# A change to a kernel

A Trainium2 kernel in raw Bass. Each change is traced through the code before it is run; then its result is given, and at the end why.

## The inputs

From the reference program:

~~~python
kernel_name = 'mk_cond_seq_d4_seqx_r4_dba1d1'
~~~

The reference program's inputs, by name, type and shape:

~~~text
x: float32 [16, 256, 256]
cond_1024: float32 [16, 256]
L0_cond_ln_g: float32 [256]
L0_cond_ln_b: float32 [256]
L0_cond_W1: float32 [256, 256]
L0_cond_b1: float32 [256]
L0_cond_W2: float32 [256, 8192]
L0_cond_b2: float32 [8192]
L1_cond_adaln_mamba_w: float32 [256, 768]
L1_cond_adaln_mamba_b: float32 [768]
L1_cond_adaln_mlp_w: float32 [256, 768]
L1_cond_adaln_mlp_b: float32 [768]
L1_cond_mlp_w1: float32 [256, 512]
L1_cond_mlp_w2: float32 [256, 512]
L1_cond_mlp_w3: float32 [512, 256]
L1_cond_fwd_in_w: float32 [256, 1024]
L1_cond_fwd_xproj_w: float32 [512, 640]
L1_cond_fwd_dt_bias: float32 [512]
L1_cond_fwd_A_log: float32 [512, 64]
L1_cond_fwd_D: float32 [512]
L1_cond_fwd_out_w: float32 [512, 256]
L1_cond_bwd_in_w: float32 [256, 1024]
L1_cond_bwd_xproj_w: float32 [512, 640]
L1_cond_bwd_dt_bias: float32 [512]
L1_cond_bwd_A_log: float32 [512, 64]
L1_cond_bwd_D: float32 [512]
L1_cond_bwd_out_w: float32 [512, 256]
L2_cond_W_mod: float32 [256, 1536]
L2_cond_b_mod: float32 [1536]
L2_cond_W_qkv: float32 [256, 3072]
L2_cond_W_out: float32 [1024, 256]
L2_cond_b_out: float32 [256]
L2_cond_W1: float32 [256, 1024]
L2_cond_b1: float32 [1024]
L2_cond_W2: float32 [1024, 256]
L2_cond_b2: float32 [256]
L3_cond_Wqkv: float32 [256, 768]
L3_cond_bqkv: float32 [768]
L3_cond_Wproj: float32 [256, 256]
L3_cond_bproj: float32 [256]
L3_cond_W1: float32 [256, 1024]
L3_cond_b1: float32 [1024]
L3_cond_W2: float32 [1024, 256]
L3_cond_b2: float32 [256]
L3_cond_Wt: float32 [256, 1536]
L3_cond_bt: float32 [1536]
L3_cond_g1: float32 [256]
L3_cond_be1: float32 [256]
L3_cond_g2: float32 [256]
L3_cond_be2: float32 [256]
~~~

## The kernel

This version passes the check below. Parts that the changes do not touch are left out, as marked.

~~~python
import numpy as np
from contextlib import ExitStack
import concourse.bass as bass
from concourse import mybir
F32 = mybir.dt.float32
BF16 = mybir.dt.bfloat16
ALU = mybir.AluOpType
ACT = mybir.ActivationFunctionType
AX = mybir.AxisListType
P = 128
NB, T, D = 16, 256, 256
PAIR = 2
UNITS = NB // PAIR
N = PAIR * T
FC = D // P
RANK = 8
DI = 2 * D
IC = DI // P
S = 64
PARTS = 3
# ... lines 21 to 23 left out
Q = 4
QR = P // Q
# ... lines 26 to 28 left out
PADH = 32
MLP = 1024
VEC = {}
def _columns():
    at = 0
# ... lines 34 to 41 left out
NVEC = _columns()
# ... lines 43 to 46 left out
NMOD = 36
def wait(eng, sem, value):
    if isinstance(value, int) and value <= 0:
        return
    eng.wait_ge(sem, value)
# ... lines 52 to 58 left out
def conditioning(nc, ctx, io, keep, scratch):
    sems = []
    GB = P // 4
    keep["az"] = ctx.enter_context(nc.sbuf_tensor("az", [P, 2 * IC, PARTS, PAIR, PAIR, S], BF16))
    with ExitStack() as c:
        def sb(name, shape, dt=F32):
            return c.enter_context(nc.sbuf_tensor(name, shape, dt))
# ... lines 66 to 70 left out
        ones, ident = sb("c_ones", [P, P]), sb("c_ident", [P, P])
# ... lines 72 to 77 left out
        sq = sb("c_sq", [P, FC, NB])
# ... lines 79 to 93 left out
        ones_set, pad_set, ident_set, mean_mm, xc_done, sq_done, var_mm, rstd_done, xn_done, hn_done = (
            sem(n) for n in ("ones", "pad", "ident", "mean", "xc", "sq", "var", "rstd", "xn", "hn"))
        ln_done, hid_mm, hid_done, sil_done, wa_mm, war_done, wat_mm, bb_mm, bb_done = (
# ... lines 97 to 100 left out
        with nc.Block() as block:
            @block.sync
            def _(sp):
# ... lines 104 to 113 left out
                at = 0
# ... lines 115 to 218 left out
            def _(dve):
# ... lines 220 to 249 left out
                for j in range(2):
                    dve.wait_ge(wat_mm, j + 1)
                    dve.tensor_tensor(
                        wa[:].rearrange("p (g j q) b -> p j g q b", g=4, j=2)[:, j],
                        pw[:, j, :].rearrange("p (q g w) -> p g q w", q=4, w=GB)[:, :, :, 0:NB],
                        vec[:, ba:ba + 32].rearrange("p (g j q) -> p j g q", g=4, j=2)[:, j, :, :, None].to_broadcast(
                            [P, 4, 4, NB]), ALU.add)
                mb = VEC["mod_b"][0]
                for j in range(3):
                    dve.wait_ge(modt_mm, j + 1)
                    dve.tensor_tensor(
                        mod[:].rearrange("p (g j q) b -> p j g q b", g=3, j=3)[:, j],
                        pm[:, j, :].rearrange("p (q g w) -> p g q w", q=4, w=GB)[:, 0:3, :, 0:NB],
                        vec[:, mb:mb + NMOD].rearrange("p (g j q) -> p j g q", g=3, j=3)[:, j, :, :, None].to_broadcast(
                            [P, 3, 4, NB]), ALU.add).then_inc(mod_done, 1)
                dve.wait_ge(mod_done, 3)
                for name in ("m_sc", "p_sc", "a2_sc", "f2_sc", "a3_sc", "f3_sc"):
                    dve.tensor_scalar(mod[:, MOD[name]:MOD[name] + 2, :], mod[:, MOD[name]:MOD[name] + 2, :],
                                      1.0, None, ALU.add).then_inc(one_done, 1)
                dve.wait_ge(one_done, 6)
                k = 0
                for g, be, sc, sh in (("g1", "be1", "a3_sc", "a3_sh"), ("g2", "be2", "f3_sc", "f3_sh")):
                    for ch in range(FC):
                        dve.scalar_tensor_tensor(mod[:, MOD[sh] + ch, :], mod[:, MOD[sc] + ch, :],
                                                 vec[:, VEC[be][0] + ch:VEC[be][0] + ch + 1],
                                                 mod[:, MOD[sh] + ch, :], ALU.mult, ALU.add).then_inc(fold, 1)
                        dve.wait_ge(fold, k + 1)
                        dve.tensor_scalar(mod[:, MOD[sc] + ch, :], mod[:, MOD[sc] + ch, :],
                                          vec[:, VEC[g][0] + ch:VEC[g][0] + ch + 1], None, ALU.mult).then_inc(fold, 1)
                        k += 2
    release(nc, sems)
def prepare(nc, ctx, io, keep, scratch):
    sems = []
    with ExitStack() as c:
        def sb(name, shape, dt=F32):
            return c.enter_context(nc.sbuf_tensor("p_" + name, shape, dt))
# ... lines 286 to 288 left out
        vec, mod, wa = keep["vec"], keep["mod"], keep["wa"]
        ones = sb("ones", [P, P])
# ... lines 291 to 305 stand in the diff
        skip = sb("skip", [P, IC, N])
        pre = sb("pre", [P, IC, N])
        sp_ = sb("soft", [P, IC, N])
        dt_ = sb("dt", [P, IC, N])
        u = sb("u", [P, IC, N])
        dp = sb("dp", [P, IC, PARTS, N], BF16)
# ... lines 312 to 325 stand in the diff
            body(0, True, True)
            with eng.Fori(1, UNITS - 2) as i:
                body(i, True, True)
            body(UNITS - 2, True, False)
# ... lines 330 to 342 stand in the diff
                def reload(i):
                    wait(sp, s["x1_done"], i + 1)
                    load(i + 1)
                def store_gate(i, r):
                    n = 2 * i + r
                    wait(sp, s["sz_done"], IC * n + IC)
                    sp.dma_start(scratch["SZ"][r, i], sz[:]).then_inc(s["sz_out"], 16)
                    wait(sp, s["skip_done"], IC * n + IC)
                    sp.dma_start(scratch["SK"][r, i], skip[:]).then_inc(s["skip_out"], 16)
                def store_bc(i, r):
                    n = 2 * i + r
                    wait(sp, s["cs_done"], 2 * n + 2)
                    sp.dma_start(scratch["C2"][r, i], cs[:]).then_inc(s["cs_out"], 16)
                    wait(sp, s["bz2"], 2 * n + 2)
                    wait(sp, s["bz1"], 2 * n + 2)
                    for j in range(PARTS):
                        for m in range(PARTS):
                            sp.dma_start(scratch["B3"][r, i, m, j].rearrange("b c t f -> t (b c) f"),
                                         bz[:, m].rearrange("t k c s -> t k (c s)")).then_inc(s["bz_out"], 16)
                def store_dt(i, r):
                    wait(sp, s["dp2"], 2 * i + r + 1)
                    for m in range(IC):
                        sp.dma_start(scratch["D3"][r, m, i].rearrange("j b c d t -> d (j b c) t"),
                                     dp[:, m].rearrange("p j (k t) -> p (j k) t", t=TS)).then_inc(s["dp_out"], 16)
                def store_u(i, r):
                    wait(sp, s["up2"], 2 * i + r + 1)
                    for m in range(IC):
                        sp.dma_start(scratch["U3"][r, m, i].rearrange("j b c t d -> t (j b c) d"),
                                     up[:, :, :, m * P:(m + 1) * P].rearrange("p j k d -> p (j k) d")
                                     ).then_inc(s["up_out"], 16)
                load(0)
                for r in range(2):
# ... lines 375 to 382 stand in the diff
                for j in range(PARTS):
                    for m in range(PARTS):
                        for b in range(PAIR):
                            sp.dma_start(scratch["A3"][:, m, j, b].rearrange("n d f -> d n f"),
                                         keep["az"][:, :, m, b].rearrange("p n c s -> p n (c s)")).then_inc(s["a_out"], 16)
                def unit(i, more, reads):
                    if later(i):
                        store_dt(i - 1, 1)
                    store_gate(i, 0)
                    if later(i):
# ... lines 393 to 405 left out
                sp.wait_ge(s["x1_out"], 16 * UNITS)
# ... lines 407 to 413 left out
            def _(pool):
                pool.memset(ident[:], 0.0).then_inc(s["z1"], 1)
# ... lines 416 to 428 stand in the diff
                def low1(i):
# ... lines 430 to 473 stand in the diff
                        for k in range(FC):
                            mm = pe.matmul(g0[:, m, :], in_w[r][:, k, m * P:(m + 1) * P], h[r][:, k, :],
                                           start=(k == 0), stop=(k == FC - 1))
                    mm.then_inc(s["xs_mm"], 1)
                def to_z(i, r, columns):
                    n = 2 * i + r
                    for m in columns:
                        if m >= 2:
                            wait(pe, s["sz_done"], IC * n + m - 1)
                        elif r == 0:
# ... lines 484 to 489 stand in the diff
                            mm = pe.matmul(g1[:, m % 2, :], in_w[r][:, k, DI + m * P:DI + (m + 1) * P], h[r][:, k, :],
                                           start=(k == 0), stop=(k == FC - 1))
                        mm.then_inc(s["z_mm"], 1)
                def to_dt(i, r):
                    wait(pe, s["xs_done"], 2 * i + r + 1)
                    for m in range(IC):
                        for k in range(IC):
                            mm = pe.matmul(g0[:, m, :], xp_w[r][:, k, m * P:(m + 1) * P], xs[r][:, k, :],
                                           start=(k == 0), stop=(k == IC - 1))
                    mm.then_inc(s["dt_mm"], 1)
                def to_bc(i, r):
# ... lines 501 to 524 stand in the diff
                        mm = pe.transpose(g1[:, q % 2, m * P:(m + 1) * P], u[:, m, q * P:(q + 1) * P], ident[:])
                    mm.then_inc(s["ut_mm"], 1)
                pe.wait_ge(s["const"], 2)
                low1(0)
                up1(0)
                low2(0)
                up2(0)
                mean(0)
                var(0)
                pe.wait_ge(s["w_in"], 16 * 8)
# ... lines 535 to 540 stand in the diff
                        turn_u(i - 1, 1, 0)
                        turn_u(i - 1, 1, 1)
                    if more:
                        up1(i + 1)
                    if later(i):
                        turn_u(i - 1, 1, 2)
# ... lines 547 to 555 stand in the diff
                        up2(i + 1)
                    to_z(i, 1, range(2))
# ... lines 558 to 564 left out
                    to_dt(i, 1)
                    turn_u(i, 0, 2)
# ... lines 567 to 582 stand in the diff
                def deviation(i):
                    wait(act, s["var_mm"], i + 1)
                    wait(act, s["xn_done"], i)
                    act.activation(rstd[:], ga[:, 1, :], ACT.Ln, bias=keep["eps"][:]).then_inc(s["ln_done"], 1)
                    wait(act, s["ln_done"], i + 1)
                    act.activation(rstd[:], rstd[:], ACT.Exp, scale=-0.5).then_inc(s["rstd_done"], 1)
                def silu_xs(i, r):
# ... lines 590 to 596 stand in the diff
                    n = 2 * i + r
                    for m in columns:
# ... lines 599 to 602 left out
                        act.activation(sz[:, m, :], g1[:, m % 2, :], ACT.Silu).then_inc(s["sz_done"], 1)
                def softplus(i, r):
                    n = 2 * i + r
                    wait(act, s["pre_done"], IC * n + IC)
                    wait(act, s["dt_done"], n)
                    wait(act, s["up2"], n)
                    act.activation(sp_[:], pre[:], ACT.Abs).then_inc(s["abs_done"], 1)
                    wait(act, s["abs_done"], n + 1)
# ... lines 611 to 626 stand in the diff
                def parts_dt(i, r):
                    n = 2 * i + r
                    wait(act, s["dt_done"], n + 1)
                    wait(act, s["dp_out"], 16 * IC * n)
                    act.copy(dp[:, :, 0, :], dt_[:]).then_inc(s["dp0"], 1)
                    wait(act, s["dres"], n + 1)
                    act.copy(dp[:, :, 1, :], pre[:]).then_inc(s["dp1"], 1)
                def first_u(i, r, q):
# ... lines 635 to 637 left out
                    wait(act, s["ut_mm"], 4 * n + q + 1)
                    act.copy(up[:, 0, q, :], g1[:, q % 2, :]).then_inc(s["up0"], 1)
                def second_u(i, r):
                    n = 2 * i + r
                    wait(act, s["ures"], 4 * n + 4)
                    act.copy(up[:, 1], sp_[:]).then_inc(s["up1"], 1)
                low(0, 1)
                gelu(0)
                low(0, 2)
                square(0)
# ... lines 648 to 653 stand in the diff
                        for q in range(4):
                            first_u(i - 1, 1, q)
                        parts_dt(i - 1, 1)
                    if more:
                        gelu(i + 1)
# ... lines 659 to 664 stand in the diff
                    parts_b(i, 0)
                    silu_xs(i, 1)
# ... lines 667 to 672 left out
                        deviation(i + 1)
                    for q in range(4):
# ... lines 675 to 682 stand in the diff
                second_u(UNITS - 1, 1)
            @block.vector
            def _(dve):
                dve.memset(ones[:], 1.0 / D).then_inc(s["const"], 1)
                def vectors(i):
                    wait(dve, s["low2_mm"], i)
                    wait(dve, s["h_done"], 4 * i)
                    dve.tensor_copy(keep["wab"][:].rearrange("p b q r k -> p b (q r k)"),
                                    wa[:, :, bass.ds(PAIR * i, PAIR)].rearrange("p m b -> p b m")).then_inc(s["vec_b"], 1)
                    dve.tensor_copy(keep["mb"][:], mod[:, :, bass.ds(PAIR * i, PAIR)].rearrange("p m b -> p b m")
                                    ).then_inc(s["vec_b"], 1)
# ... lines 694 to 700 stand in the diff
                    dve.tensor_tensor(xc[:], x1[:], ga[:, 0, None, :].to_broadcast([P, FC, N]),
                                      ALU.subtract).then_inc(s["xc_done"], 1)
                def scale(i):
                    wait(dve, s["rstd_done"], i + 1)
                    dve.tensor_tensor(xc[:], xc[:], rstd[:, None, :].to_broadcast([P, FC, N]),
                                      ALU.mult).then_inc(s["xn_done"], 1)
                    wait(dve, s["xn_done"], i + 1)
                    wait(dve, s["z_mm"], 2 * IC * i)
                    wait(dve, s["vec_b"], 2 * i + 2)
                    for k in range(FC):
                        for b in range(PAIR):
                            dve.tensor_scalar(h[0][:, k, b * T:(b + 1) * T], xc[:, k, b * T:(b + 1) * T],
                                              keep["mb"][:, b, MOD["m_sc"] + k:MOD["m_sc"] + k + 1],
                                              keep["mb"][:, b, MOD["m_sh"] + k:MOD["m_sh"] + k + 1],
                                              ALU.mult, ALU.add).then_inc(s["h_done"], 1)
                    wait(dve, s["h_done"], 4 * i + 4)
                    dve.tensor_copy(h[1][:].rearrange("p c (b t) -> p (c b) t", t=T)[:, :, ::-1],
                                    h[0][:].rearrange("p c (b t) -> p (c b) t", t=T)).then_inc(s["hr_done"], 1)
                def before_softplus(i, r):
                    n = 2 * i + r
                    wait(dve, s["dt_mm"], n + 1)
                    wait(dve, s["dp1"], n)
                    wait(dve, s["dp2"], n)
                    db = VEC[f"dtb{r}"][0]
                    for m in range(IC):
                        dve.tensor_scalar(pre[:, m, :], g0[:, m, :], vec[:, db + m:db + m + 1], None,
                                          ALU.add).then_inc(s["pre_done"], 1)
                def skipped(i, r):
                    n = 2 * i + r
                    wait(dve, s["skip_out"], 16 * n)
                    d0 = VEC[f"D{r}"][0]
                    for m in range(IC):
                        wait(dve, s["sz_done"], IC * n + m + 1)
                        dve.scalar_tensor_tensor(skip[:, m, :], xs[r][:, m, :], vec[:, d0 + m:d0 + m + 1],
                                                 sz[:, m, :], ALU.mult, ALU.mult).then_inc(s["skip_done"], 1)
                def to_dt(i, r):
# ... lines 737 to 743 stand in the diff
                    n = 2 * i + r
                    wait(dve, s["bc_mm"], n + 1)
                    wait(dve, s["cs_out"], 16 * n)
                    for b in range(PAIR):
                        dve.tensor_copy(cs[b * S:(b + 1) * S, :, b],
                                        g1[b * S:(b + 1) * S, 0, b * T:(b + 1) * T]).then_inc(s["cs_done"], 1)
                def remainders_b(i, r):
                    n = 2 * i + r
                    wait(dve, s["bz0"], 2 * n + 2)
                    wait(dve, s["bz1"], 2 * n)
                    wait(dve, s["bz2"], 2 * n)
# ... lines 755 to 761 stand in the diff
                    wait(dve, s["bres_done"], n + 1)
                    for b in range(PAIR):
                        dve.tensor_tensor(bz[:, 2, 2 * b:2 * b + 2, b, :], bres[:, 2 * b:2 * b + 2, :],
                                          bz[:, 1, 2 * b:2 * b + 2, b, :], ALU.subtract).then_inc(s["bz2"], 1)
                def remainders_dt(i, r):
                    n = 2 * i + r
                    wait(dve, s["dp0"], n + 1)
                    wait(dve, s["dt_done"], n + 1)
                    dve.tensor_tensor(pre[:], dt_[:], dp[:, :, 0, :], ALU.subtract).then_inc(s["dres"], 1)
                    wait(dve, s["dp1"], n + 1)
                    wait(dve, s["dres"], n + 1)
                    dve.tensor_tensor(dp[:, :, 2, :], pre[:], dp[:, :, 1, :], ALU.subtract).then_inc(s["dp2"], 1)
                def first_rest_u(i, r):
                    n = 2 * i + r
                    wait(dve, s["dt_done"], n + 1)
                    for q in range(4):
                        wait(dve, s["up0"], 4 * n + q + 1)
                        dve.tensor_tensor(sp_[:, q, :], g1[:, q % 2, :], up[:, 0, q, :], ALU.subtract).then_inc(s["ures"], 1)
                def second_rest_u(i, r):
                    n = 2 * i + r
                    wait(dve, s["up1"], n + 1)
                    wait(dve, s["ures"], 4 * n + 4)
                    dve.tensor_tensor(up[:, 2], sp_[:], up[:, 1], ALU.subtract).then_inc(s["up2"], 1)
                vectors(0)
                dve.memset(bz[:], 0.0).then_inc(s["z2"], 1)
# ... lines 787 to 792 left out
                def unit(i, more, reads):
                    if later(i):
                        first_rest_u(i - 1, 1)
                        remainders_dt(i - 1, 1)
                        second_rest_u(i - 1, 1)
                    before_softplus(i, 0)
                    skipped(i, 0)
                    take_c(i, 0)
                    to_dt(i, 0)
                    remainders_b(i, 0)
                    if more:
                        residual(i + 1)
                    remainders_dt(i, 0)
# ... lines 806 to 810 left out
                    if reads:
                        vectors(i + 2)
                    first_rest_u(i, 0)
                    before_softplus(i, 1)
                    second_rest_u(i, 0)
                    take_c(i, 1)
                    to_dt(i, 1)
                    remainders_b(i, 1)
                units(dve, unit)
                first_rest_u(UNITS - 1, 1)
                remainders_dt(UNITS - 1, 1)
                second_rest_u(UNITS - 1, 1)
    release(nc, sems)
def scan(nc, ctx, io, keep, scratch):
    TB = TS
    NT = T // TB
    FG = 1024 // TB
    STEPS = P // FG
    TQ = TB // Q
    STRIDE = 2
    HALVES = STEPS // STRIDE
    RING = 3
# ... lines 833 to 840 left out
    with ExitStack() as c:
        def sb(name, shape, dt=F32):
            return c.enter_context(nc.sbuf_tensor("s_" + name, shape, dt))
# ... lines 844 to 848 left out
        dl = [sb(f"dl{e}", [P, QR, TB], BF16) for e in range(2)]
        ul = [sb(f"ul{e}", [P, TQ, P], BF16) for e in range(2)]
        al = [sb(f"al{e}", [P, QR, P], BF16) for e in range(HB)]
# ... lines 852 to 856 left out
        ident = sb("ident", [P, P])
# ... lines 858 to 861 left out
        py = [c.enter_context(nc.psum_tensor(f"s_py{e}", [P, 512], F32)) for e in range(2)]
# ... lines 863 to 888 left out
        with nc.Block() as block:
            @block.sync
            def _(sp):
                def of_unit(n):
                    return (n // (IC * UNITS)) * UNITS + n % UNITS
                def rows(tile, q):
# ... lines 895 to 953 left out
            def _(pe):
# ... lines 955 to 1000 left out
                def sequence(n, first, last, z):
                    for e in range(NT):
                        k = NT * n + e
                        more = not (last and e == NT - 1)
                        for j in range(STEPS):
# ... lines 1006 to 1009 left out
                            elif more:
                                to, at = ahead(n, e, 1)
# ... lines 1012 to 1029 left out
            def _(act):
# ... lines 1031 to 1049 left out
                def sequence(n, first, last, z):
                    for e in range(NT):
                        k = NT * n + e
                        for j in range(STEPS):
# ... lines 1054 to 1058 left out
                            at = j // STRIDE
# ... lines 1060 to 1073 left out
            def _(pool):
# ... lines 1075 to 1091 left out
                def carry(n, e, z):
                    k = NT * n + e
                    to, before = (z + e) % HB, (z + e - 1) % HB
                    for g in range(2):
                        rows = slice(P // 2 * g, P // 2 * (g + 1))
# ... lines 1097 to 1110 left out
            def _(dve):
# ... lines 1112 to 1115 left out
                def sequence(n, first, last, z):
                    for e in range(NT):
# ... lines 1118 to 1120 left out
                        for j in range(HALVES):
# ... lines 1122 to 1124 left out
                            rows = slice(STRIDE * FG * j, STRIDE * FG * (j + 1))
# ... lines 1126 to 1130 left out
class Jobs:
# ... lines 1132 to 1146 left out
    def before(self, i, name):
        k = self.names.index(name) - self.ring
        at = i if k >= 0 else i - 1
        return self.reader[k], self.start[self.reader[k]] + at * self.per[self.reader[k]] + self.upto[k]
def finish_scan(nc, ctx, io, keep, scratch):
    sems = []
    with ExitStack() as c:
        def sb(name, shape, dt=F32):
            return c.enter_context(nc.sbuf_tensor("f_" + name, shape, dt))
# ... lines 1156 to 1164 left out
        ones = sb("ones", [P, P])
# ... lines 1166 to 1171 left out
        xc, sq, h, xo = (sb(n, [P, FC, N]) for n in ("xc", "sq", "h", "xo"))
# ... lines 1173 to 1188 left out
        with nc.Block() as block:
# ... lines 1190 to 1315 left out
            def _(dve):
# ... lines 1317 to 1331 left out
                def residual(n, e, m):
# ... lines 1333 to 1336 left out
                    for b in range(PAIR):
                        cols = slice(b * T, (b + 1) * T)
# ... lines 1339 to 1348 left out
                def scale(n, e, last):
# ... lines 1350 to 1354 left out
                    for m in range(FC):
                        for b in range(PAIR):
                            cols = slice(b * T, (b + 1) * T)
# ... lines 1358 to 1360 left out
                def product(i, m):
                    wait(dve, s["back_mm"], back.made(i, f"l{m}"))
                    wait(dve, s["back_a"], back.taken(i, f"g{m}"))
                    dve.tensor_tensor(prod[:, m, :], ps[:, back.bank(f"l{m}"), :], gate[:, m, :], ALU.mult
                                      ).then_inc(s["back_v"], 1)
                def last_residual(i, e, m):
# ... lines 1367 to 1369 left out
                    for b in range(PAIR):
                        cols = slice(b * T, (b + 1) * T)
# ... lines 1372 to 1413 left out
def transformer(nc, ctx, io, keep, scratch, layer, x_from, x_to):
    HR, dh = (DH2, DH2) if layer == 2 else (DH3, DH3)
    HT = P // HR
    MT = H // HT
    VW = H * HR
    HALF = P // 2
# ... lines 1420 to 1428 left out
    RING, SR, TR = 6, 4, 4
# ... lines 1430 to 1433 left out
    with ExitStack() as c:
        def sb(name, shape, dt=F32):
            return c.enter_context(nc.sbuf_tensor(f"t{layer}_" + name, shape, dt))
# ... lines 1437 to 1444 left out
        ones, ident = sb("ones", [P, P]), sb("ident", [P, P])
# ... lines 1446 to 1449 left out
        x1h, q1h, x2h, q2h = (sb(n, [P, N]) for n in ("x1h", "q1h", "x2h", "q2h"))
# ... lines 1451 to 1455 left out
        rows_of = sb("rows", [P, PT])
# ... lines 1457 to 1485 left out
        with nc.Block() as block:
            @block.sync
            def _(sp):
# ... lines 1489 to 1491 left out
                def unpadded():
                    sp.dma_start(hid[:, 0:6, :].rearrange("p (c n) m -> p c (n m)", c=FC),
                                 io["Wqkv3"].rearrange("(c p) m -> p c m", p=P)).then_inc(s["wqkv_in"], 16)
                    for a in range(2):
                        for j in range(4):
                            to = slice(HALF * a + HR * j, HALF * a + HR * (j + 1))
                            of, at = slice(PADH * j, PADH * j + HR), VEC["bq3"][0] + a
# ... lines 1499 to 1533 left out
            def _(pool):
# ... lines 1535 to 1540 left out
                    pool.tensor_tensor(x1h[:], x[e][:, 0, :], x[e][:, 1, :], ALU.add).then_inc(s["x1h"], 1)
# ... lines 1542 to 1551 left out
                def slot(i, e, more, after):
                    for n in range(HEADS):
                        at = n % RING
# ... lines 1555 to 1566 left out
            def _(pe):
# ... lines 1568 to 1573 left out
                def project(n, some):
                    for name in qkv.names[some]:
                        e, value = qkv.before(n, name)
                        wait(pe, s["qkv_" + e], value)
                        for k in range(FC):
# ... lines 1579 to 1585 left out
                            else:
                                at = ("qk".index(name[0]) * MT + int(name[1:])) * P
# ... lines 1588 to 1598 left out
                def scores(i, p):
                    wait(pe, s["exp"], i * HEADS + 2 * p + 2 - SR)
                    b, tile, v = p // PT // MT, p // PT % MT, p % PT
                    for e in range(2):
                        for g in range(2):
                            n, rows = 2 * p + g, slice(HALF * g, HALF * (g + 1))
# ... lines 1605 to 1709 left out
            def _(act):
# ... lines 1711 to 1752 left out
                def slot(i, e, more, after):
                    for n in range(HEADS + 2 * TURN):
                        if n < HEADS:
                            at = n % RING
# ... lines 1757 to 1782 left out
            def _(dve):
# ... lines 1784 to 1808 left out
                def modulate(h, vectors, name, done):
                    for m in range(FC):
                        for b in range(PAIR):
                            cols = slice(b * T, (b + 1) * T)
# ... lines 1813 to 1833 left out
                def residual(i, e, gate, what, m, bias, dst, source, done):
                    wait(dve, s["job_mm"], jobs.made(i, f"{what}{m}"))
                    for b in range(PAIR):
                        cols = slice(b * T, (b + 1) * T)
# ... lines 1838 to 1855 left out
                    dve.tensor_scalar(rows_of[:], rows_of[:], SCALE, None, ALU.mult).then_inc(s["rows"], 1)
# ... lines 1857 to 1870 left out
                def slot(i, e, more, after):
# ... lines 1872 to 1874 left out
                    for n in range(HEADS + 2 * PV + 2):
                        if NORM <= n < HEADS + NORM:
                            m = n - NORM
                            wait(dve, s["exp"], i * HEADS + m + 1)
                            at = m % RING
# ... lines 1880 to 1936 left out
def program(nc, io, out):
    def dram(name, shape, dt=F32):
        return nc.dram_tensor(name, shape, dt, kind="Internal").ap()
# ... lines 1940 to 1944 left out
    scratch = {
# ... lines 1946 to 1957 left out
    with ExitStack() as ctx:
        def sb(name, shape, dt=F32):
            return ctx.enter_context(nc.sbuf_tensor(name, shape, dt))
        keep = {"vec": sb("vec", [P, NVEC]), "mod": sb("mod", [P, NMOD, NB]), "wa": sb("wa", [P, 32, NB]),
                "eps": sb("eps", [P, 1]), "mb": sb("mb", [P, PAIR, NMOD]),
                "wab": sb("wab", [P, PAIR, 2, RANK, FC])}
# ... lines 1964 to 2009 left out
def kernel(**inputs):
# ... lines 2011 to 2015 left out
    io = {n[3:]: nc.dram_tensor(n, v.shape, mybir.dt.from_np(v.dtype), kind="ExternalInput").ap()
# ... lines 2017 to 2022 left out
~~~

## The check

Each version is built for the chip and then run in the instruction-level simulator with its race detector on. The run must end, and the outputs must be finite and agree with the reference within bounds. A version can fail by a data race, a semaphore race, a deadlock, NaN or inf, wrong values, a read of memory that it has not written, or a refusal by the build. The simulator fills memory that was never written with NaN and refuses most reads of bytes that still belong to an earlier tile.

## Change 1, to the kernel above

~~~diff
--- before.py
+++ after.py
@@ -291,15 +291,16 @@
         ident = sb("ident", [P, P])
         in_w = [sb(f"in_w{r}", [P, FC, 2 * DI]) for r in range(2)]
         xp_w = [sb(f"xp_w{r}", [P, IC, DI + 2 * S]) for r in range(2)]
-        cdup = [sb(f"cdup{r}", [P, IC, 2, S]) for r in range(2)]
+        cb_w = [sb(f"cb_w{r}", [P, IC, 2, S]) for r in range(2)]
         x = sb("x", [P, FC, N])
-        bb = sb("bb", [RANK, 2, PAIR, D])
-        lows = sb("low", [RANK, 2, N])
+        bb = sb("bb", [QR + RANK, 2, D])
+        lows = sb("low", [QR + RANK, 2, T])
         g = sb("g", [P, FC, N])
         x1 = sb("x1", [P, FC, N])
         xc = sb("xc", [P, FC, N])
         sq = sb("sq", [P, FC, N])
         rstd = sb("rstd", [P, N])
+        x1h, sqh = sb("x1h", [P, N]), sb("sqh", [P, N])
         h = [sb(f"h{r}", [P, FC, N]) for r in range(2)]
         xs = [sb(f"xs{r}", [P, IC, N]) for r in range(2)]
         sz = sb("sz", [P, IC, N])
@@ -312,14 +313,15 @@
         up = sb("up", [P, PARTS, 4, DI], BF16)
         bz = sb("bz", [P, PARTS, 4, PAIR, S], BF16)
         bres = sb("bres", [P, 4, S])
+        brow = sb("brow", [P, T])
         cs = sb("cs", [P, T, PAIR])
         g0 = c.enter_context(nc.psum_tensor("p_g0", [P, 4, 512], F32))
         g1 = c.enter_context(nc.psum_tensor("p_g1", [P, 2, 512], F32))
         ga = c.enter_context(nc.psum_tensor("p_ga", [P, 2, 512], F32))
         names = ("w_in x_in bb_in const z1 z2 low1_mm low1_done up1_mm gelu_done low2_mm low2_done up2_mm "
-                 "x1_done x1_out mean_mm xc_done sq_done var_mm ln_done rstd_done xn_done h_done hr_done "
+                 "x1_done x1_out x1h mean_mm xc_done sq_done sqh var_mm ln_done rstd_done xn_done h_done hr_done "
                  "xs_mm xs_done z_mm sz_done skip_done dt_mm pre_done abs_done soft_e soft_done dt_done u_done "
-                 "vec_b dp0 dres dp1 dp2 ut_mm up0 ures up1 up2 bc_mm bz0 bres_done bz1 bz2 cs_done "
+                 "vec_b dp0 dres dp1 dp2 ut_mm up0 ures up1 up2 bc_mm brow_done bt_mm bz0 bres_done bz1 bz2 cs_done "
                  "sz_out skip_out dp_out up_out bz_out cs_out a_out").split()
         s = {n: sem(n) for n in names}
         def units(eng, body):
@@ -330,13 +332,20 @@
             body(UNITS - 1, False, False)
         def later(i):
             return not (isinstance(i, int) and i == 0)
+        def turned_b(b):
+            return g1[:, 1, 0:2 * P].rearrange("p (k e s) -> p e k s", e=2, s=S)[:, 1 - b]
+        def by_sequence(tile):
+            return tile[:].rearrange("p m (b t) -> p b m t", t=T)
+        def rank(b):
+            return slice(QR * b, QR * b + RANK)
         with nc.Block() as block:
             @block.sync
             def _(sp):
                 def load(i):
                     sp.dma_start(x[:], io["xT"][i]).then_inc(s["x_in"], 16)
-                    sp.dma_start(bb[:], scratch["BB"].rearrange("q r (i b) d -> i r q (b d)", b=PAIR)[i]
-                                 ).then_inc(s["bb_in"], 16)
+                    for b in range(PAIR):
+                        sp.dma_start(bb[rank(b)], scratch["BB"].rearrange("q r (i b) d -> b i r q d", b=PAIR)[b, i]
+                                     ).then_inc(s["bb_in"], 16)
                 def front(i):
                     wait(sp, s["x1_done"], i + 1)
                     sp.dma_start(scratch["X1"][i], x1[:]).then_inc(s["x1_out"], 16)
@@ -375,8 +384,8 @@
                     sp.dma_start(in_w[r][:], io["in_w"][r].rearrange("(c p) m -> p c m", p=P)).then_inc(s["w_in"], 16)
                     sp.dma_start(xp_w[r][:], io["xproj_w"][r].rearrange("(c p) m -> p c m", p=P)).then_inc(s["w_in"], 16)
                     for e in range(2):
-                        sp.dma_start(cdup[r][:, :, e, :],
-                                     io["xproj_w"][r][:, DI + S:DI + 2 * S].rearrange("(c p) m -> p c m", p=P)
+                        at = DI + S * (1 - e)
+                        sp.dma_start(cb_w[r][:, :, e, :], io["xproj_w"][r][:, at:at + S].rearrange("(c p) m -> p c m", p=P)
                                      ).then_inc(s["w_in"], 16)
                 front(0)
                 reload(0)
@@ -416,13 +425,26 @@
                 pool.wait_ge(s["z1"], 1)
                 pool.affine_select(out=ident[:], in_=ident[:], compare_op=ALU.not_equal, fill=1.0, base=0,
                                    pattern=[[-1, P]], channel_multiplier=1).then_inc(s["const"], 1)
+                def product(i, r):
+                    n = 2 * i + r
+                    wait(pool, s["dt_done"], n + 1)
+                    wait(pool, s["xs_done"], n + 1)
+                    wait(pool, s["ut_mm"], 4 * n)
+                    for b in range(PAIR):
+                        cols = slice(b * T, (b + 1) * T)
+                        pool.tensor_tensor(u[:, :, cols], dt_[:, :, cols], xs[r][:, :, cols], ALU.mult
+                                           ).then_inc(s["u_done"], 1)
+                def halves(i):
+                    wait(pool, s["x1_done"], i + 1)
+                    pool.tensor_tensor(x1h[:], x1[:, 0, :], x1[:, 1, :], ALU.add).then_inc(s["x1h"], 1)
+                    wait(pool, s["sq_done"], i + 1)
+                    pool.tensor_tensor(sqh[:], sq[:, 0, :], sq[:, 1, :], ALU.add).then_inc(s["sqh"], 1)
+                halves(0)
                 def unit(i, more, reads):
-                    for r in range(2):
-                        n = 2 * i + r
-                        wait(pool, s["dt_done"], n + 1)
-                        wait(pool, s["xs_done"], n + 1)
-                        wait(pool, s["ut_mm"], 4 * n)
-                        pool.tensor_tensor(u[:], dt_[:], xs[r][:], ALU.mult).then_inc(s["u_done"], 1)
+                    product(i, 0)
+                    if more:
+                        halves(i + 1)
+                    product(i, 1)
                 units(pool, unit)
             @block.tensor
             def _(pe):
@@ -430,44 +452,40 @@
                     pe.wait_ge(s["x_in"], 16 * i + 16)
                     wait(pe, s["vec_b"], 2 * i + 2)
                     wait(pe, s["xc_done"], i)
-                    for b in range(PAIR):
-                        for k in range(FC):
-                            mm = pe.matmul(ga[0:RANK, 0, b * T:(b + 1) * T], keep["wab"][:, b, 0, :, k],
+                    for k in range(FC):
+                        for b in range(PAIR):
+                            mm = pe.matmul(ga[rank(b), 0, 0:T], keep["wab"][:, b, 0, :, k],
                                            x[:, k, b * T:(b + 1) * T], start=(k == 0), stop=(k == FC - 1))
                     mm.then_inc(s["low1_mm"], 1)
                 def up1(i):
-                    pe.wait_ge(s["bb_in"], 16 * i + 16)
-                    wait(pe, s["low1_done"], i + 1)
+                    pe.wait_ge(s["bb_in"], 32 * i + 32)
+                    wait(pe, s["low1_done"], 2 * i + 2)
                     wait(pe, s["ln_done"], i)
                     for m in range(FC):
                         for b in range(PAIR):
-                            mm = pe.matmul(ga[:, m, b * T:(b + 1) * T], bb[:, 0, b, m * P:(m + 1) * P],
-                                           lows[:, 0, b * T:(b + 1) * T], start=True, stop=True)
+                            mm = pe.matmul(ga[:, b, m * T:(m + 1) * T], bb[rank(b), 0, m * P:(m + 1) * P],
+                                           lows[rank(b), 0, :], start=True, stop=True)
                     mm.then_inc(s["up1_mm"], 1)
                 def low2(i):
                     wait(pe, s["gelu_done"], i + 1)
-                    for b in range(PAIR):
-                        for k in range(FC):
-                            mm = pe.matmul(ga[0:RANK, 0, b * T:(b + 1) * T], keep["wab"][:, b, 1, :, k],
+                    for k in range(FC):
+                        for b in range(PAIR):
+                            mm = pe.matmul(ga[rank(b), 0, 0:T], keep["wab"][:, b, 1, :, k],
                                            g[:, k, b * T:(b + 1) * T], start=(k == 0), stop=(k == FC - 1))
                     mm.then_inc(s["low2_mm"], 1)
                 def up2(i):
-                    wait(pe, s["low2_done"], i + 1)
+                    wait(pe, s["low2_done"], 2 * i + 2)
                     for m in range(FC):
                         for b in range(PAIR):
-                            mm = pe.matmul(ga[:, m, b * T:(b + 1) * T], bb[:, 1, b, m * P:(m + 1) * P],
-                                           lows[:, 1, b * T:(b + 1) * T], start=True, stop=True)
+                            mm = pe.matmul(ga[:, b, m * T:(m + 1) * T], bb[rank(b), 1, m * P:(m + 1) * P],
+                                           lows[rank(b), 1, :], start=True, stop=True)
                     mm.then_inc(s["up2_mm"], 1)
                 def mean(i):
-                    wait(pe, s["x1_done"], i + 1)
-                    for k in range(FC):
-                        mm = pe.matmul(ga[:, 0, :], ones[:], x1[:, k, :], start=(k == 0), stop=(k == FC - 1))
-                    mm.then_inc(s["mean_mm"], 1)
+                    wait(pe, s["x1h"], i + 1)
+                    pe.matmul(ga[:, 0, :], ones[:], x1h[:], start=True, stop=True).then_inc(s["mean_mm"], 1)
                 def var(i):
-                    wait(pe, s["sq_done"], i + 1)
-                    for k in range(FC):
-                        mm = pe.matmul(ga[:, 1, :], ones[:], sq[:, k, :], start=(k == 0), stop=(k == FC - 1))
-                    mm.then_inc(s["var_mm"], 1)
+                    wait(pe, s["sqh"], i + 1)
+                    pe.matmul(ga[:, 1, :], ones[:], sqh[:], start=True, stop=True).then_inc(s["var_mm"], 1)
                 def to_xs(i, r):
                     wait(pe, s["pre_done"], IC * (2 * i + r))
                     for m in range(IC):
@@ -484,6 +502,7 @@
                             wait(pe, s["ures"], 4 * n - 1 + m)
                         elif m == 0:
                             wait(pe, s["cs_done"], 2 * n)
+                            wait(pe, s["brow_done"], 2 * n)
                         else:
                             wait(pe, s["bres_done"], n)
                         for k in range(FC):
@@ -501,24 +520,28 @@
                     n = 2 * i + r
                     wait(pe, s["sz_done"], IC * n + IC)
                     wait(pe, s["ures"], 4 * n)
-                    for k in range(IC):
-                        pe.matmul(g1[:, 0, :], cdup[r][:, k, :, :].rearrange("p e s -> p (e s)"), xs[r][:, k, :],
-                                  start=(k == 0), stop=(k == IC - 1))
-                    for q in range(4):
+                    for b in range(PAIR):
                         for k in range(IC):
-                            mm = pe.matmul(g1[:, 1, q * S:(q + 1) * S], xs[r][:, k, q * P:(q + 1) * P],
-                                           xp_w[r][:, k, DI:DI + S], start=(k == 0), stop=(k == IC - 1))
+                            w = xp_w[r][:, k, DI:DI + 2 * S] if b else cb_w[r][:, k, :, :].rearrange("p e s -> p (e s)")
+                            mm = pe.matmul(g1[:, 0, b * T:(b + 1) * T], w, xs[r][:, k, b * T:(b + 1) * T],
+                                           start=(k == 0), stop=(k == IC - 1))
                     mm.then_inc(s["bc_mm"], 1)
+                def turn_b(i, r):
+                    wait(pe, s["brow_done"], 2 * (2 * i + r) + 2)
+                    for q in range(2):
+                        mm = pe.transpose(g1[:, 1, q * P:(q + 1) * P], brow[:, q * P:(q + 1) * P], ident[:])
+                    mm.then_inc(s["bt_mm"], 1)
                 def turn_u(i, r, q):
                     n = 2 * i + r
-                    if q == 0:
-                        wait(pe, s["u_done"], n + 1)
+                    if q % 2 == 0:
+                        wait(pe, s["u_done"], 2 * n + q // 2 + 1)
                     if q >= 2:
                         wait(pe, s["ures"], 4 * n + q - 1)
                     elif r == 0:
                         wait(pe, s["sz_done"], IC * (n + 1) + 3 + q)
                     elif q == 0:
                         wait(pe, s["cs_done"], 2 * n + 2)
+                        wait(pe, s["brow_done"], 2 * n + 2)
                     else:
                         wait(pe, s["bres_done"], n + 1)
                     for m in range(IC):
@@ -535,6 +558,8 @@
                 def unit(i, more, reads):
                     wait(pe, s["h_done"], 4 * i + 4)
                     to_xs(i, 0)
+                    if later(i):
+                        turn_b(i - 1, 1)
                     if more:
                         low1(i + 1)
                     if later(i):
@@ -547,9 +572,10 @@
                         turn_u(i - 1, 1, 3)
                     to_dt(i, 0)
                     to_z(i, 0, range(IC))
+                    to_bc(i, 0)
                     if more:
                         low2(i + 1)
-                    to_bc(i, 0)
+                    turn_b(i, 0)
                     wait(pe, s["hr_done"], i + 1)
                     to_xs(i, 1)
                     if more:
@@ -567,16 +593,18 @@
                     turn_u(i, 0, 3)
                     to_bc(i, 1)
                 units(pe, unit)
+                turn_b(UNITS - 1, 1)
                 for q in range(4):
                     turn_u(UNITS - 1, 1, q)
             @block.scalar
             def _(act):
                 def low(i, k):
                     wait(act, s[f"low{k}_mm"], i + 1)
-                    act.copy(lows[:, k - 1, :], ga[0:RANK, 0, :]).then_inc(s[f"low{k}_done"], 1)
+                    for b in range(PAIR):
+                        act.copy(lows[rank(b), k - 1, :], ga[rank(b), 0, 0:T]).then_inc(s[f"low{k}_done"], 1)
                 def gelu(i):
                     wait(act, s["up1_mm"], i + 1)
-                    act.activation(g[:], ga[:], ACT.Gelu).then_inc(s["gelu_done"], 1)
+                    act.activation(by_sequence(g), ga[:].rearrange("p b (m t) -> p b m t", t=T), ACT.Gelu).then_inc(s["gelu_done"], 1)
                 def square(i):
                     wait(act, s["xc_done"], i + 1)
                     act.activation(sq[:], xc[:], ACT.Square).then_inc(s["sq_done"], 1)
@@ -590,7 +618,7 @@
                     n = 2 * i + r
                     wait(act, s["xs_mm"], n + 1)
                     wait(act, s["bc_mm"], n - 1)
-                    wait(act, s["u_done"], n - 1)
+                    wait(act, s["u_done"], 2 * n - 2)
                     wait(act, s["skip_done"], IC * (n - 1))
                     act.activation(xs[r][:], g0[:], ACT.Silu).then_inc(s["xs_done"], 1)
                 def silu_z(i, r, columns):
@@ -611,16 +639,21 @@
                     act.activation(sp_[:], sp_[:], ACT.Exp, scale=-1.0).then_inc(s["soft_e"], 1)
                     wait(act, s["soft_e"], n + 1)
                     act.activation(sp_[:], sp_[:], ACT.Ln, bias=1.0).then_inc(s["soft_done"], 1)
+                def rows_b(i, r):
+                    n = 2 * i + r
+                    wait(act, s["bc_mm"], n + 1)
+                    wait(act, s["bt_mm"], n)
+                    for b in range(PAIR):
+                        rows = slice(S * (1 - b), S * (2 - b))
+                        act.copy(brow[rows], g1[rows, 0, b * T:(b + 1) * T]).then_inc(s["brow_done"], 1)
                 def parts_b(i, r):
                     n = 2 * i + r
-                    wait(act, s["bc_mm"], n + 1)
+                    wait(act, s["bt_mm"], n + 1)
                     wait(act, s["bz_out"], 16 * PARTS * PARTS * n)
                     if isinstance(n, int) and n == 0:
                         act.wait_ge(s["z2"], 2)
                     for b in range(PAIR):
-                        act.copy(bz[:, 0, 2 * b:2 * b + 2, b, :],
-                                 g1[:, 1, 2 * b * S:(2 * b + 2) * S].rearrange("p (k s) -> p k s", s=S)
-                                 ).then_inc(s["bz0"], 1)
+                        act.copy(bz[:, 0, 2 * b:2 * b + 2, b, :], turned_b(b)).then_inc(s["bz0"], 1)
                     wait(act, s["bres_done"], n + 1)
                     for b in range(PAIR):
                         act.copy(bz[:, 1, 2 * b:2 * b + 2, b, :], bres[:, 2 * b:2 * b + 2, :]).then_inc(s["bz1"], 1)
@@ -648,6 +681,8 @@
                 deviation(0)
                 def unit(i, more, reads):
                     silu_xs(i, 0)
+                    if later(i):
+                        parts_b(i - 1, 1)
                     if more:
                         low(i + 1, 1)
                     if later(i):
@@ -659,6 +694,7 @@
                     if later(i):
                         second_u(i - 1, 1)
                     silu_z(i, 0, range(IC))
+                    rows_b(i, 0)
                     if more:
                         low(i + 1, 2)
                     softplus(i, 0)
@@ -675,8 +711,9 @@
                         first_u(i, 0, q)
                     second_u(i, 0)
                     softplus(i, 1)
-                    parts_b(i, 1)
+                    rows_b(i, 1)
                 units(act, unit)
+                parts_b(UNITS - 1, 1)
                 for q in range(4):
                     first_u(UNITS - 1, 1, q)
                 parts_dt(UNITS - 1, 1)
@@ -694,7 +731,8 @@
                 def residual(i):
                     wait(dve, s["up2_mm"], i + 1)
                     wait(dve, s["x1_out"], 16 * i)
-                    dve.tensor_tensor(x1[:], x[:], ga[:], ALU.add).then_inc(s["x1_done"], 1)
+                    dve.tensor_tensor(by_sequence(x1), by_sequence(x), ga[:].rearrange("p b (m t) -> p b m t", t=T),
+                                      ALU.add).then_inc(s["x1_done"], 1)
                 def centre(i):
                     wait(dve, s["mean_mm"], i + 1)
                     wait(dve, s["x1_done"], i + 1)
@@ -737,7 +775,7 @@
                     n = 2 * i + r
                     wait(dve, s["soft_done"], n + 1)
                     wait(dve, s["pre_done"], IC * n + IC)
-                    wait(dve, s["u_done"], n)
+                    wait(dve, s["u_done"], 2 * n)
                     wait(dve, s["dp0"], n)
                     dve.scalar_tensor_tensor(dt_[:], pre[:], 0.0, sp_[:], ALU.max, ALU.add).then_inc(s["dt_done"], 1)
                 def take_c(i, r):
@@ -755,7 +793,7 @@
                     for b in range(PAIR):
                         bres_op = dve.tensor_tensor(
                             bres[:, 2 * b:2 * b + 2, :],
-                            g1[:, 1, 2 * b * S:(2 * b + 2) * S].rearrange("p (k s) -> p k s", s=S),
+                            turned_b(b),
                             bz[:, 0, 2 * b:2 * b + 2, b, :], ALU.subtract)
                     bres_op.then_inc(s["bres_done"], 1)
                     wait(dve, s["bz1"], 2 * n + 2)
~~~

### Trace

1. The hunks, in order.
- Tiles: `cdup` becomes `cb_w`; `bb` becomes [40,2,256], `lows` [40,2,256]; new `x1h`, `sqh`, `brow`.
- New semaphores `x1h`, `sqh`, `brow_done`, `bt_mm`; helpers `turned_b` (g1 bank 1), `by_sequence`, `rank` (partitions 0:8 and 32:40).
- `load`: two `bb` DMAs; `cb_w` holds C then B columns.
- Pool: `product` increments `u_done` twice; `halves` writes `x1h`, `sqh`.
- PE: `low1/low2` write `ga[rank(b), 0, 0:T]`; `up1/up2` write bank b; `mean/var` are single matmuls; `to_bc` writes bank 0 only; new `turn_b` writes g1 bank 1; the calls are reordered.
- ACT: `low` copies twice; new `rows_b`; `parts_b` waits on `bt_mm`, and `parts_b(·,1)` moves into the next unit.
- DVE: `residual` relaid, `u_done` count doubled, `bres` reads `turned_b`.

2. Counts. `bb_in` gains 32 per load and `up1` waits `32 * i + 32`; the next load waits `x1_done` i+1, which follows `up2(i)`, so the two DMAs of one load are the only ones in flight. `w_in` is still 4 DMAs per r, 8 × 16. `low*_done` gains 2 per unit, waits are `2 * i + 2`. `u_done`: PE q=0 waits 2n+1 (columns 0:256, covering q=0,1), q=2 waits 2n+2; DVE `2 * n` and ACT `2 * n - 2` are the old n and n−1 doubled. All agree.

3. Interleaved accumulation in `low1`. Do the two open groups in bank 0 clear each other's bits? The Trainium skill, page "PSUM — Partial Sum Buffer", states that a first matmul clears bits over the bank only on the quadrants it writes. Partitions 0:8 are quadrant 0, 32:40 quadrant 1, so the groups are independent. In `up1`, b=0 uses row tile 0 into bank 0 and b=1 row tile 32 into bank 1: different row tiles never share a bank. Layouts: `ga` is [p, b, (m t)], matched by `by_sequence`.

4. Values of B and C. For b=0, `at = DI + S * (1 - e)` gives C on partitions 0:64, B on 64:128; for b=1 `xp_w` gives B on 0:64, C on 64:128. `take_c` reads partitions `b*S:(b+1)*S`, which is C in both. `rows_b` reads 64:128 for b=0 and 0:64 for b=1, which is B. After the transposes, bank 1 columns are (q, partition of brow); `turned_b(0)` takes e=1, partitions 64:128, sequence 0. Correct.

5. Pool operands. `x1h`, `sqh`, `u` are SBUF only. `x1h` rewrite at i+1 waits `x1_done` i+2, which follows `up2(i+1)`, later than `mean(i)` on PE. `sqh` rewrite waits `sq_done`, behind `xc_done`, behind `mean(i+1)`, behind `var(i)` on PE. `x1` rewrite by `residual(i+1)` needs `up2_mm`, after `mean(i)`, which waited `x1h`. Closed by those chains.

6. Does the move of `parts_b(i-1,1)` deadlock? DVE ends unit i−1 in `remainders_b(i-1,1)`, waiting `bz0` 2n+2. ACT must pass `silu_xs(i,0)`, needing `xs_mm` from PE `to_xs(i,0)`, which waits `h_done` 4i+4 and `pre_done` `IC * 2i`. `before_softplus(i-1,1)` is printed earlier in the DVE unit. The place of `scale(i)` is in lines 806 to 810, left out; the printed tail does not contain it, and the remaining definitions have no other place. PE then runs `turn_b(i-1,1)` on `brow_done` 2n+2 from `rows_b(i-1,1)`, the end of ACT unit i−1. `parts_b` gets `bt_mm`, writes `bz0`, DVE gives `bres_done`, ACT `bz1`. It also waits `bz_out` 144n with n=2i−1, the store of (i−1,0); where `store_bc` stands is left out. The printed SP order puts `store_dt(i-1,1)` first, waiting `dp2`, which follows `remainders_b(i-1,1)`; that needs only the store of (i−1,0), data ready in unit i−1. No cycle on the printed lines.

7. Bank 0 of g1 after `to_bc`. Before the change ACT read bank 1 (`parts_b`) and DVE read bank 0 (`take_c`). Now both wait only for `bc_mm` n+1:
- ACT `rows_b`: `wait(act, s["bc_mm"], n + 1)`, `wait(act, s["bt_mm"], n)`, reads `g1[64:128, 0, 0:256]`, then `g1[0:64, 0, 256:512]`.
- DVE `take_c`: `wait(dve, s["bc_mm"], n + 1)`, `cs_out`, reads `g1[0:64, 0, 0:256]`, then `g1[64:128, 0, 256:512]`.
First copies: ACT quadrants 2,3, DVE quadrants 0,1. Second copies: ACT 0,1, DVE 2,3. In lockstep they are disjoint, but is ACT's second copy ordered against DVE's first? At n=0, ACT runs `silu_z(0,0)` then `rows_b(0,0)`; no wait on `cs_done`. DVE runs `skipped(0,0)` (waits `sz_done`, `skip_out`) then `take_c(0,0)`; no wait on `brow_done`, which only PE waits on. DVE can still be in the four `skipped` ops when ACT finishes its first copy, so ACT's b=1 read and DVE's b=0 read fall on bank 0, quadrants 0 and 1, together; likewise ACT b=0 with DVE b=1 on quadrants 2,3. The Trainium skill, page "PSUM — Partial Sum Buffer", states that a ScalarE read and a VectorE read on one bank × quadrant collide, even on disjoint columns, and return wrong data. Nothing orders these pairs: a bank conflict, first at unit 0, r=0. For r=1, `rows_b(i,1)` follows `softplus(i,1)`, waiting `pre_done`, from `before_softplus(i,1)`, which precedes `take_c(i,1)`; again unordered.

8. Do engines already share a g1 bank elsewhere? `first_rest_u` waits `up0` 4n+q+1 before reading the bank `first_u` read; `remainders_b` waits `bz0` 2n+2 before reading bank 1; `deviation` waits `xn_done`. Every ACT/DVE pair on one bank is chained by a semaphore in the passing code, and step 7 is the one pair lacking it.

9. Writers to g1. `turn_b(i,0)` writes bank 1; the last readers are `silu_z` m=3 (PE waited `sz_done` `IC * n + IC` in `to_bc`) and `ures` 4n. `turn_b(i-1,1)`: `to_bc(i-1,1)` waited `ures` 4n, and for n=2i−1 that covers all four turns of (i−1,0). Overwrites of bank 0 after `to_bc` wait `cs_done` and `brow_done`; overwrites of bank 1 wait `bres_done`. For `turn_u(i-1,1,1)`, `bres_done` n+1 follows `turn_b(i-1,1)` in PE order. `to_z(i,0)` m=0,1 waits `ures` `4n-1+m`. `brow` rewrite waits `bt_mm` n. These close.

10. `bz` part 2 and `bres`: ACT waits `bz_out` 144n before part 0; DVE waits `bz0` after it, and `bz1`, `bz2` 2n before rewriting `bres`. Ordered. Moving `low2(i+1)` after `to_bc` keeps its `gelu_done` wait on `ga`.

11. Space. Added: 2048+2048+1024 bytes; removed: `bb` 4096→2048, `lows` 4096→2048. Net 1024 bytes per partition; the sum is skipped as the growth is small.

12. Weighing. Counts, layouts and write-after-read chains close. One fault remains: `rows_b` and `take_c` read the same bank and quadrants of g1 from two engines with no semaphore between them, on every unit from n=0. The forecast is a PSUM bank conflict reported as a race; the doubt is that both accesses are reads of disjoint bytes, and the Trainium skill does not say whether the simulator reports such a pair.

Verdict before the run: it fails with a data race (chance of passing: 40 in 100).

### Result

The version failed with a data race.

~~~text
PsumBankConflict: PSUM bank conflict (core 0): Activation READ(p_g1) and the earlier DVE READ(p_g1) both use PSUM bank 4, partitions 64-95, and nothing orders them: the earlier instruction is DVE instruction #56 and engine Activation is only synchronized with DVE instructions through #46.
Prior Instruction I-2190 : DVE TensorCopy out=[dt.float32@p_cs_set+32769:[[512, 64], [2, 256]]] in=[dt.float32@p_g1_set+65792:[[1024, 64], [1, 256]]]  update:S[p_cs_done]++1
Current Instruction I-1653 : ACT TensorCopy wait:S[p_bc_mm]>=1 out=[dt.float32@p_brow_set+16384:[[256, 64], [1, 256]]] in=[dt.float32@p_g1_set+65536:[[1024, 64], [1, 256]]]  update:S[p_brow_done]++1
~~~

## Trying a fix

Step 7 found it: PSUM bank 4 is bank 0 of `g1`. I-1653 is `rows_b`'s b=0 copy (`p_bc_mm` >= 1, so n=0), and I-2190, DVE #56, is `take_c`'s b=1 copy. They share partitions 64-95; ACT knows DVE only through #46.

~~~diff
--- before.py
+++ after.py
@@ -783,4 +783,5 @@
                     wait(dve, s["bc_mm"], n + 1)
                     wait(dve, s["cs_out"], 16 * n)
+                    wait(dve, s["brow_done"], 2 * n + 2)
                     for b in range(PAIR):
                         dve.tensor_copy(cs[b * S:(b + 1) * S, :, b],
~~~

`brow_done` gains 2 per n, so 2 * n + 2 puts both ACT copies before both DVE copies. The new risk is a cycle, but `to_dt`, right after `take_c`, already waits on a `softplus` that stands after `rows_b(i, 0)` and just before `rows_b(i, 1)`. Later ACT reads of bank 0 follow PE writes that waited `cs_done`. No space is added. The left-out SP order of `store_bc`, or a hidden second fault, keeps some doubt. Chance of passing: 85 in 100.

The patched version passed the check.

The run confirms that ordering `take_c` behind both `rows_b` copies is enough for the check; the patched version was not run on a chip. The patch cures the fault: `take_c`'s first copy shares quadrants with the second `rows_b` copy, so the wait needs the count 2 * n + 2. It gives up any overlap of the two engines' copies. A wait on `cs_done` in `rows_b` is another place to mend; it was not run.

## Why change 1 failed

The rule is in the Trainium skill, page "PSUM — Partial Sum Buffer": two engines on one bank × quadrant at once collide, read against read and at disjoint columns too. Before the change, ScalarE's `parts_b` read bank 1 of `g1` after `bc_mm` while `take_c` read bank 0, so the shared wait did no harm.

A chip would be harmed whenever the two reads overlap in time: by that page, `PSUM_COLLISION` and wrong data in `brow` or `cs` (not run).

The trace in hindsight. Step 7 decided it: its "ACT b=0 with DVE b=1 on quadrants 2,3" is the reported pair. One example in step 8 is misplaced: `deviation` reads `ga`, not `g1`, and its `xn_done` wait guards the SBUF tile `rstd`; the conclusion does not rest on it.

The result settles the doubt in step 12: the simulator reports two reads of disjoint bytes in one bank × quadrant.

Steps 5 and 6 rested on left-out lines: the places of `mean` and `var` in the PE unit, of `scale(i)`, and of `store_bc`. The patched version keeps `halves` and the moved `parts_b(i - 1, 1)`, and passed, so both hold in the simulator.

To carry over. When a change adds or moves an access to a PSUM tile, read or write, list the accesses of the other engines among TensorE, ScalarE and VectorE to the same bank and 32-partition quadrant, and find the semaphore wait, or the chain of them, that orders each pair. A shared wait on the producing matmul, or disjoint columns, does not separate the two reads.
